# A change to a kernel

A Trainium2 kernel in raw Bass. Each change is traced through the code before it is run; then its result is given, and at the end why.

## The inputs

From the reference program:

~~~python
kernel_name = 'mk_decoder_postln_d1_seqx_r4_7f85cb'
~~~

The reference program's inputs, by name, type and shape:

~~~text
x: float32 [4, 512, 256]
ctx_1024: float32 [4, 1601, 256]
L0_attn_W_in: float32 [1024, 256]
L0_attn_conv_w: float32 [512, 1, 4]
L0_attn_conv_b: float32 [512]
L0_attn_W_x: float32 [48, 512]
L0_attn_W_dt: float32 [512, 16]
L0_attn_b_dt: float32 [512]
L0_attn_A_log: float32 [512, 16]
L0_attn_D: float32 [512]
L0_attn_W_out: float32 [256, 512]
L0_xattn_g1: float32 [256]
L0_xattn_b1: float32 [256]
L0_xattn_g2: float32 [256]
L0_xattn_b2: float32 [256]
L0_xattn_Wq: float32 [256, 1024]
L0_xattn_Wkv: float32 [256, 2048]
L0_xattn_Wout: float32 [1024, 256]
L0_ffn_router_w: float32 [8, 256]
L0_ffn_expert_bias: float32 [8]
L0_ffn_w1: float32 [8, 512, 256]
L0_ffn_w3: float32 [8, 512, 256]
L0_ffn_w2: float32 [8, 256, 512]
L0_ffn_sw1: float32 [2, 512, 256]
L0_ffn_sw3: float32 [2, 512, 256]
L0_ffn_sw2: float32 [2, 256, 512]
~~~

## The kernel

This version passes the check below. Parts that the changes do not touch are left out, as marked.

~~~python
from contextlib import ExitStack
import concourse.bass as bass
from concourse import mybir
F32 = mybir.dt.float32
F32R = mybir.dt.float32r
BF16 = mybir.dt.bfloat16
ALU = mybir.AluOpType
ACT = mybir.ActivationFunctionType
AX_X = mybir.AxisListType.X
P = 128
B, S, DM = 4, 512, 256
TT = S // P
KD = DM // P
EPS = 1e-5
DI, NS, DC, DTR = 512, 16, 4, 16
CT = DI // P
BATCHES = [B - 1] + list(range(B - 1))
KEPT = {}
def mamba(nc, *given):
# ... lines 20 to 26 stand in the diff
    for i in range(B):
        passing += [("t", i + 1, k) for k in range(KD)] if i + 1 < B else []
# ... lines 29 to 34 left out
    kept_bc = nc.dram_tensor("m_kept_bc", (B, NS, 2 * S), F32, kind="Internal").ap()
    KEPT.update(x=x, dtu=kept_dtu, y=kept_y, z=kept_z, bc=kept_bc, w_out_t=w_out_t)
    with ExitStack() as ctx:
        def sb(name, shape, dt=F32):
            return ctx.enter_context(nc.sbuf_tensor(name, shape, dt))
        def sem(name):
            return ctx.enter_context(nc.semaphore(name))
        ring = ctx.enter_context(nc.psum_tensor("m_ring", [P, 4, 512], F32))
# ... lines 43 to 62 left out
        x_loaded = sem("m_x_loaded")
        x_in_free = sem("m_x_in_free")
        consts_set = sem("m_consts_set")
# ... lines 66 to 71 left out
        dve_step = sem("m_dve_step")
# ... lines 73 to 82 left out
        bc_kept = sem("m_bc_kept")
# ... lines 84 to 91 left out
        var_ready = sem("m_var_ready")
# ... lines 93 to 97 left out
        def bank(what):
            return ring[:, place[what] % 4]
# ... lines 100 to 104 left out
        def _(sp):
# ... lines 106 to 114 left out
            for i in range(B + 1):
# ... lines 116 to 124 left out
                if i == 1:
                    for j, v in enumerate(gammas):
                        sp.dma_start(gb[:, j], v).then_inc(gammas_loaded, 16)
                    src = ctx_rows[BATCHES[0]]
                    sp.dma_start(rows[:, 0:CTX_T - 1], src[0:(CTX_T - 1) * P].rearrange("(t p) d -> p t d", p=P)
                                 ).then_inc(rows_loaded, 16)
                    sp.dma_start(rows[0:CL, CTX_T - 1], src[(CTX_T - 1) * P:LC]).then_inc(rows_loaded, 16)
                if b >= 0:
# ... lines 133 to 138 stand in the diff
                if 0 <= b < B - 1:
                    sp.wait_ge(dt_ready, b + 1)
# ... lines 141 to 143 left out
                if 0 <= b < B - 1:
                    sp.wait_ge(y0_ready, b + 1)
                    sp.dma_start(kept_y[b], y0[:].rearrange("p c s -> p (c s)")).then_inc(y0_kept, 16)
            sp.wait_ge(z_kept, 16 * (B - 1))
            sp.wait_ge(bc_kept, 32 * B)
            sp.wait_ge(y0_kept, 16 * (B - 1))
            sp.wait_ge(dt_kept, 16 * (B - 1))
# ... lines 151 to 156 stand in the diff
            nc.gpsimd.memset(wdt[:], 0.0).then_inc(consts_set, 1)
            nc.gpsimd.memset(ident[:], 0.0)
            nc.gpsimd.memset(xs_pad[:], 0.0).then_inc(consts_set, 1)
            pool.wait_ge(consts_set, 2)
# ... lines 161 to 239 left out
        def _(dve):
            dve.wait_ge(consts_set, 3)
            dve.wait_ge(w_loaded, 16 * 7)
            steps = [0]
            def step(ins):
                steps[0] += 1
                ins.then_inc(dve_step, 1)
                dve.wait_ge(dve_step, steps[0])
            def convolve(i, j):
                if j == 0 and i > 0:
                    dve.wait_ge(xs_ready, i * CT)
                for c in range(CT):
# ... lines 252 to 254 left out
                    if j == 0:
                        ins = nc.vector.tensor_scalar(cv[:, c], tap, w, None, ALU.mult)
                    else:
# ... lines 258 to 263 stand in the diff
                dve.wait_ge(xd_full, b + 1)
                if b > 0:
                    dve.wait_ge(bc_kept, 32 * b)
# ... lines 267 to 276 left out
            def finish_dt(b):
# ... lines 278 to 284 left out
                nc.vector.tensor_tensor(dt, ew[:], relu_dt[:], ALU.add).then_inc(dt_ready, 1)
                dve.wait_ge(dt_ready, b + 1)
# ... lines 287 to 298 stand in the diff
                    r = CL if t == CTX_T - 1 else P
                    ins = nc.vector.bn_aggr(mv[0:r, t], stats[0:r, t])
                step(ins)
                nc.vector.tensor_scalar(mv[:, 0:CTX_T, 1], mv[:, 0:CTX_T, 1], EPS, None, ALU.add).then_inc(var_ready, 1)
            dve.wait_ge(a_set, 1)
            step(nc.vector.tensor_scalar(a_neg[:], a_neg[:], -1.0, None, ALU.mult))
            for i in range(B + 1):
                b = i - 1
                if i < B:
# ... lines 308 to 315 stand in the diff
                    clip_dt(b)
                if i == B - 1:
# ... lines 318 to 328 left out
            def wait_bank(what):
                if place[what] >= 4:
                    pe.wait_ge(front_read, place[what] - 3)
# ... lines 332 to 379 left out
H, DH, LC = 16, 64, 1601
HG = 4
NH = B * H
NG = H // HG
GW = HG * DH
KV = LC + S
KVP = KV + KV % 2
KT = -(-KV // P)
KL = KV - (KT - 1) * P
CTX_T = -(-LC // P)
CL = LC - (CTX_T - 1) * P
KC = [(c, min(512, KVP - c)) for c in range(0, KVP, 512)]
KTAIL = KC[-1][1]
VB = [(2 * i, 2) for i in range(7)] + [(14, 1), (15, 1), (16, 1)]
NT = CTX_T + TT
PREP = [(2 * i, 2, P, 2 * i * P) for i in range(CTX_T // 2)] + [(CTX_T - 1, 1, CL, (CTX_T - 1) * P)]
# ... lines 396 to 399 left out
FX = 4
FS = 4
V_EARLY = 6
NX = TT * (len(KC) - 1) + 1
NU = CT * NS
U_STEP = 2.85
def beside(g):
    at = {kt: [] for kt in range(KT)}
# ... lines 408 to 417 left out
    if j % 2 == 1 and more:
        at[0].append(("Q", (g + 1) // 2, 0))
        for i in range(len(KC)):
            at[1 + i].append(("K", (g + 1) // 2, i))
    if j == HG - 1 and more:
        for i in range(V_EARLY):
            at[6 + 2 * i if i < 5 else 15].append(("V", (g + 1) // HG, i))
# ... lines 425 to 430 stand in the diff
        at[15].append(("G", b + 1, 0))
        for t in range(CTX_T):
            at[t].append(("S", b + 1, t))
# ... lines 434 to 452 left out
LAG_H, LAG_C = 2, 3
N_CTX = CTX_T // 2 + 1
# ... lines 455 to 461 stand in the diff
        early += [("V", 0, i - 1)] if 0 <= i - 1 < V_EARLY else []
        early += [("K", 0, i // 2 - 1)] if i in (2, 4, 6) else []
    steps = [[] for _ in range(NU + 16)]
    for u in range(NU):
        steps[u].append(("D", 0, u))
        steps[u + LAG_H].append(("H", 0, u))
# ... lines 468 to 496 stand in the diff
        def sb(name, shape, dt=F32):
            return ctx.enter_context(nc.sbuf_tensor(name, shape, dt))
        def sem(name):
            return ctx.enter_context(nc.semaphore(name))
        carry = sb("a_carry", [P, 2, CT, S])
        y = sb("a_y", [P, CT, S])
        bc_gate = sb("a_bc", [P, CT, S])
        shared = sb("a_shared", [P, CTX_T * DM + 2 * TT * DM])
        wt = sb("a_wt", [P, 6, KD, GW], F32R)
        rows = shared[:, 0:CTX_T * DM].rearrange("p (t d) -> p t d", d=DM)
        ident = sb("a_ident", [P, P])
        a_neg = sb("a_aneg", [P, CT, NS])
        gb = sb("a_gb", [P, 4, KD])
        stats = sb("a_stats", [P, NT, 6])
# ... lines 511 to 518 stand in the diff
        ring = ctx.enter_context(nc.psum_tensor("a_ring", [P, 2, 512], F32))
        kvh = sb("a_kvh", [P, KD, KVP], F32R)
        kvl = sb("a_kvl", [P, KD, KVP], F32R)
# ... lines 522 to 527 left out
        early = sb("a_early", [P, 6 * S + 2 * KVP + 32])
        vals = sb("a_vals", [P, KT * HG, DH + 1])
        o_sb = sb("a_osb", [P, 2, S])
        wo_sb = sb("a_wo", [P, 2, HG, DM + 1])
        lat = shared[:, CTX_T * DM:CTX_T * DM + TT * DM].rearrange("p (t d) -> p t d", d=DM)
        turned = shared[:, CTX_T * DM + TT * DM:].rearrange("p (i k n) -> p i k n", i=2, k=KD)
        bc = bc_gate[:].rearrange("p (i j) s -> p i j s", j=2)
        gate = bc_gate[:]
# ... lines 536 to 546 stand in the diff
        rinv = sb("a_rinv", [P, TT])
# ... lines 548 to 556 stand in the diff
        ring_full = sem("a_ring_full")
        ring_high = sem("a_ring_high")
        ring_free = [sem(f"a_ring_free{i}") for i in range(2)]
        turned_ready = sem("a_turned_ready")
        turned_high = sem("a_turned_high")
        turned_low = sem("a_turned_low")
# ... lines 563 to 572 left out
        var_ready = sem("a_var_ready")
        rstd_ready = sem("a_rstd_ready")
        rows_ready = sem("a_rows_ready")
        dve_step = sem("a_dve_step")
        x_loaded = sem("a_x_loaded")
        w_out_loaded = sem("a_w_out_loaded")
# ... lines 579 to 591 stand in the diff
        dbx_ready = sem("a_dbx_ready")
        scanned = sem("a_scanned")
        seen_ready = sem("a_seen_ready")
        y_added = sem("a_y_added")
        gated = sem("a_gated")
# ... lines 597 to 599 left out
        def of(g):
            return 0 if g % 2 == 0 else 1 + g // 2 % 2
# ... lines 602 to 613 stand in the diff
            return st[:, c % 2]
        def p_of(k):
            return carry[:, k // 2, 2 + k % 2]
        def x1_rows(b, t):
            return x1[:, BATCHES[b] * TT + t]
# ... lines 619 to 628 left out
        def wait_inputs_free(engine, b, u, r=2):
# ... lines 630 to 641 left out
        def _(sp):
            wo_src = wo.rearrange("(h p) d -> p h d", p=DH)
            def load_rows(b):
                sp.wait_ge(y_added, b * NU)
                src = ctx_rows[BATCHES[b]]
# ... lines 647 to 649 left out
            def load_wo(n):
                sp.dma_start(wo_sb[0:DH, n % 2, :, 0:DM], wo_src[:, n % NG * HG:(n % NG + 1) * HG]).then_inc(wo_loaded, 16)
            def load_first(m):
                pair, n = divmod(m, NS)
                if m >= 4:
                    wait_multiplied(sp, 0, 2 * (m - 4) + 1)
                sp.dma_start(bc_first[m % 4].rearrange("p i s -> p (i s)"),
                             KEPT["bc"][BATCHES[0], n].partition_broadcast(P)).then_inc(first_loaded[m % 4], 16)
# ... lines 658 to 670 left out
            def load_batch(b):
                sp.wait_ge(ring_full, AT["P", b - 1, TT - 1] + 1)
                sp.dma_start(y[:].rearrange("p c s -> p (c s)"), KEPT["y"][BATCHES[b]]).then_inc(y_loaded, 16)
                sp.wait_ge(turned_low, b * len(PREP))
                src = KEPT["dtu"][BATCHES[b]]
                for c in range(2):
# ... lines 677 to 694 stand in the diff
                if g > 1:
                    sp.wait_ge(st_full, (g - 1) * KT)
                own = slice(0, DH) if g % 2 == 0 else slice(DH, P)
                sp.dma_start(k_one[g % 2][0:DH, :].bitcast(F32), keys_of(g)[own, :].bitcast(F32)
                             ).then_inc(kone_loaded[g % 2], 16)
            def load_weights(n):
                sp.wait_ge(ring_full, AT["K", 2 * n - 1, len(KC) - 1] + 1)
                sp.dma_start(wt[:].rearrange("p i k n -> p (i k n)").bitcast(F32), w_dram[n % NG]).then_inc(w_loaded, 16)
                if n > 1:
# ... lines 704 to 709 stand in the diff
                    slot = h * KT + kt
                    if kt == (1 if g % 2 == 0 else 8) and g + 1 < NH:
# ... lines 712 to 725 left out
        def _(pool):
            nc.gpsimd.memset(kvh[:, :, KV:KVP].bitcast(F32), 0.0)
# ... lines 728 to 757 stand in the diff
                        nc.gpsimd.tensor_tensor(dbx_first[:, u % FX], dtu_of(0, c, 1), bc_first[u // 2 % 4][:, 0],
                                                ALU.mult).then_inc(dbx_pool, 1)
# ... lines 760 to 796 left out
            for g in range(NH):
                for kt in range(KT):
                    for what in BESIDE[g][kt]:
# ... lines 800 to 803 left out
                        elif what in POW:
                            make_rstd(what)
# ... lines 806 to 813 stand in the diff
                act.wait_ge(ring_full, AT[what] + 1)
                if c < N_CTX:
                    made = turned_first(what)
# ... lines 817 to 824 stand in the diff
                first = 0 if t < CTX_T else 2
                for k in range(KD):
                    a = nc.scalar.activation(turned[:, c % 2, k, 0:n * r], ring[:, bank(what), k * 2 * P:k * 2 * P + n * r],
                                             ACT.Identity, bias=gb[:, first + 1, k:k + 1], scale=gb[:, first, k:k + 1])
# ... lines 829 to 835 stand in the diff
                act.wait_ge(ring_full, AT[what] + 1)
                if kind == "Q":
                    if n == 0:
                        act.wait_ge(ring_full, AT["P", 0, TT - 1] + 1)
# ... lines 840 to 849 left out
                a.then_inc(ring_high, 1)
            def decays(b, u):
                if b == 0:
                    pair, n, c = first_unit(u)
# ... lines 854 to 862 stand in the diff
                if u == 0:
                    act.wait_ge(dtu_loaded, 48 * b)
                nc.scalar.activation(inputs(b, u)[0], dtu_of(b, c, 0), ACT.Exp,
                                     scale=a_neg[:, c, n:n + 1]).then_inc(decay_ready, 1)
            def turn_row(g):
                act.wait_ge(row_full, g + 1)
                nc.scalar.activation(qm[of(g)][DH:DH + 1, :], mx[0:1, 1, :], ACT.Copy, scale=-1.0).then_inc(row_done, 1)
            def make(what):
                if what in HIGH:
# ... lines 872 to 877 stand in the diff
                    decays(*what[1:])
# ... lines 879 to 898 left out
                        make(what)
# ... lines 900 to 910 stand in the diff
                dve.wait_ge(dve_step, steps[0])
# ... lines 912 to 927 left out
            def latent_sums(b):
# ... lines 929 to 931 left out
                for t in range(TT):
                    s = nc.vector.bn_aggr(mv[:, CTX_T + t], stats[:, CTX_T + t])
# ... lines 934 to 956 stand in the diff
                t, n, r, col = PREP[i]
                if i == 0 and b > 0:
                    dve.wait_ge(rstd_ready, POW["A", b, 1] + 1)
                if t == CTX_T:
                    dve.wait_ge(rstd_ready, POW["L", b, 0] + 1)
                for j in range(t, t + n):
                    if j < CTX_T:
                        src = dst = rows[0:r, j]
                    else:
                        src, dst = x1_rows(b, j - CTX_T), lat[:, j - CTX_T]
# ... lines 967 to 982 stand in the diff
                    dve.wait_ge(dbx_ready, late(b, u) + 1)
# ... lines 984 to 986 left out
                nc.vector.tensor_tensor_scan(state_of(b, u), dA, dB, 0.0, ALU.mult, ALU.add).then_inc(scanned, 1)
# ... lines 988 to 998 stand in the diff
                    dve.wait_ge(x_loaded, 16 * B)
                dve.wait_ge(ring_full, AT[what] + 1)
                nc.vector.tensor_tensor(x1_rows(b, t), x1_rows(b, t), ring[:, bank(what), 0:DM],
                                        ALU.add).then_inc(ring_free[bank(what)], 1)
            def low_rows(what):
                t, n, r, col = PREP[what[2]]
# ... lines 1005 to 1007 left out
                    o = nc.vector.tensor_tensor(kvl[:, :, col:col + n * r], turned_first(("T",) + what[1:]),
                                                kvh[:, :, col:col + n * r].bitcast(F32), ALU.subtract)
                    o.then_inc(turned_low, 1)
                    dve.wait_ge(turned_low, c + 1)
                    dve.sem_inc(ring_free[bank(("T",) + what[1:])], 1)
# ... lines 1013 to 1015 left out
            def low(what):
# ... lines 1017 to 1031 left out
                else:
                    t, w = VB[i]
                    r = tile_rows(t)
                    made = ring[0:r, k, 0:w * GW].rearrange("p (a d) -> p a d", d=DH)
# ... lines 1036 to 1051 left out
            def add_out(what):
# ... lines 1053 to 1056 left out
                row = x1_rows(g // H, t)
# ... lines 1058 to 1069 left out
            def norm_rows(b, what):
                dve.wait_ge(rstd_ready, POW[what] + 1)
                for t in range(TT):
                    s = nc.vector.tensor_scalar(x1_rows(b, t), x1_rows(b, t), end_mv[:, t, 0:1], end_rstd[:, t:t + 1],
                                                ALU.subtract, ALU.mult)
# ... lines 1075 to 1087 stand in the diff
                elif kind == "S":
                    row_stats(what)
                elif kind == "A":
# ... lines 1091 to 1119 left out
            for what in AFTER:
                make(what)
# ... lines 1122 to 1131 stand in the diff
                if b > 0:
                    pe.wait_ge(rows_ready, TT + (b - 1) * len(PREP) + i + 1)
                elif i >= N_CTX:
                    pe.wait_ge(rows_ready, t + n - CTX_T)
                wait_bank(what)
                for k in range(KD):
                    for j in range(n):
                        src = rows[0:r, t + j] if t < CTX_T else lat[:, t + j - CTX_T]
# ... lines 1140 to 1142 left out
            def product(out, lh, ll, rh, rl):
                terms = [(x, y, k) for x, y in ((lh, rh), (lh, rl), (ll, rh)) for k in range(KD)]
                for j, (x, y, k) in enumerate(terms):
                    mm = nc.tensor.matmul(out, x(k), y(k), start=(j == 0), stop=(j == len(terms) - 1))
                return mm
            def project(what):
                kind, n, i = what
                k0 = bank(what)
                if kind == "Q":
                    if n % (H // 2) == 0:
                        pe.wait_ge(turned_low, (n // (H // 2) + 1) * len(PREP))
                    if n > 0 and n % 2 == 0:
                        pe.wait_ge(w_loaded, 16 * (n // 2))
# ... lines 1156 to 1162 stand in the diff
                    c, w = KC[i]
                    mm = product(ring[:, k0, 0:w], *[lambda k, m=m: m[:, k, n % 2 * P:(n % 2 + 1) * P] for m in (wkh, wkl)],
                                 *[lambda k, m=m: m[:, k, c:c + w] for m in (kvh, kvl)])
                else:
                    t, w = VB[i]
                    r = tile_rows(t)
                    for j in range(w):
                        c = (t + j) * P
                        mm = product(ring[0:r, k0, j * GW:(j + 1) * GW],
# ... lines 1172 to 1177 stand in the diff
                elif i == 0:
                    wait_evicted(pe, ("Q", g // 2, 0))
                if i % TT == 0:
                    wait_evicted(pe, ("K", g // 2, i // TT))
# ... lines 1182 to 1215 left out
            def project_out(what):
# ... lines 1217 to 1222 left out
                nc.tensor.matmul(ring[:, bank(what), 0:DM + 1], o_sb[0:DH + 1, g % 2, t * P:(t + 1) * P],
                                 wo_sb[0:DH + 1, g // HG % 2, g % HG], start=True, stop=True).then_inc(ring_full, 1)
            def sum_state(u):
# ... lines 1226 to 1237 stand in the diff
                elif kind == "X":
                    row_scores(what[1], what[2])
                elif kind == "M":
# ... lines 1241 to 1245 left out
                elif kind == "T":
                    turn(what)
# ... lines 1248 to 1254 stand in the diff
                if s >= 2:
                    pe.wait_ge(exp_done, s - 1)
# ... lines 1257 to 1286 left out
E, NSH, TOPK, HID = 8, 2, 2, 512
MT = HID // P
NTILE = B * TT
SLOTS = B * S * TOPK // P + E - 1
# ... lines 1291 to 1293 left out
def experts(nc, router_t, expert_bias, w1_t, w3_t, w2_t, x2, out):
    x2_dram = nc.dram_tensor("e_x2_dram", (NTILE * P, DM), F32, kind="Internal").ap()
    y_dram = nc.dram_tensor("e_y_dram", (SLOTS * P, DM), F32, kind="Internal").ap()
    with ExitStack() as ctx:
        def sb(name, shape, dt=F32):
            return ctx.enter_context(nc.sbuf_tensor(name, shape, dt))
        def sem(name):
            return ctx.enter_context(nc.semaphore(name))
        ps_h = ctx.enter_context(nc.psum_tensor("e_h", [P, 2, 2, 512], F32))
        ps_o = ctx.enter_context(nc.psum_tensor("e_o", [P, TT, 512], F32))
# ... lines 1304 to 1310 left out
        gate = sb("e_gate", [P, 2, S])
        with nc.sbuf_tensor("e_gh", [P, MT, S], F32R) as gh, nc.sbuf_tensor("e_gl", [P, MT, S], F32R) as gl:
# ... lines 1313 to 1321 left out
        ident = sb("e_ident", [P, P])
# ... lines 1323 to 1340 left out
        index = sb("e_index", [P, SLOTS], U32)
        stats = sb("e_stats", [P, NTILE, 6])
        mv = sb("e_mv", [P, NTILE, 2])
        rstd = sb("e_rstd", [P, NTILE])
        half = sb("e_half", [P, TT])
# ... lines 1346 to 1350 left out
        before, ones, keep = [spare[:, 5376 + i * P:5376 + (i + 1) * P] for i in range(3)]
        early = spare[:, 5760:5760 + SLOTS * E].rearrange("p (j e) -> p j e", e=E)
        above = gate[:].rearrange("p r s -> p (r s)").rearrange("p (t e j) -> p t e j", e=E, j=E)
        small = [raw[:, i * P:(i + 1) * P] for i in range(8)]
        logits, rank = [s.rearrange("p (t e) -> p t e", e=E) for s in small[6:8]]
# ... lines 1356 to 1368 left out
        consts_set = sem("e_consts_set")
        first_loaded = [sem(f"e_first_loaded{j}") for j in range(3)]
# ... lines 1371 to 1380 left out
        dve_step = sem("e_dve_step")
# ... lines 1382 to 1406 left out
        var_ready = sem("e_var_ready")
        rstd_ready = sem("e_rstd_ready")
# ... lines 1409 to 1559 left out
            def step(ins):
                steps[0] += 1
                ins.then_inc(dve_step, 1)
                dve.wait_ge(dve_step, steps[0])
# ... lines 1564 to 1954 left out
def decoder(nc, t, out):
    with nc.sbuf_tensor("rows", [P, B * TT, DM], F32) as x:
# ... lines 1957 to 1972 left out
~~~

## The check

Each version is built for the chip and then run in the instruction-level simulator with its race detector on. The run must end, and the outputs must be finite and agree with the reference within bounds. A version can fail by a data race, a semaphore race, a deadlock, NaN or inf, wrong values, a read of memory that it has not written, or a refusal by the build. The simulator fills memory that was never written with NaN and refuses most reads of bytes that still belong to an earlier tile.

## Change 1, to the kernel above

~~~diff
--- before.py
+++ after.py
@@ -20,7 +20,7 @@
     KEPT["given"] = given
 def prepare(nc, ctx_rows, gammas, wq, wkv, w_dram, held):
     x, w_in_t, conv_w, conv_b, w_x_t, w_dt_t, b_dt, a_log, d_skip, w_out_t, x1 = KEPT["given"]
-    carry, y0, zs, rows, wt, ident, a_neg, gb, stats, mv, rstd, half = held
+    carry, y0, zs, rows, wt, ident, a_neg, gb, stats, mv, rstd, half, fetched = held
     dt, du = carry[:, 0], carry[:, 1]
     XD = DTR + 2 * NS
     passing = [("t", 0, k) for k in range(KD)] + [("x", 0, c) for c in range(CT)]
@@ -133,6 +133,11 @@
                     sp.wait_ge(xd_ready, b + 1)
                     sp.dma_start(kept_bc[b, :, 0:S], xdf[DTR:DTR + NS, :]).then_inc(bc_kept, 16)
                     sp.dma_start(kept_bc[b, :, S:2 * S], xdf[DTR + NS:DTR + 2 * NS, :]).then_inc(bc_kept, 16)
+                if b == B - 1:
+                    sp.wait_ge(bc_kept, 32 * B)
+                    for n, (place_of, loaded) in enumerate(fetched):
+                        sp.dma_start(place_of.rearrange("p i s -> p (i s)"), kept_bc[b, n].partition_broadcast(P)
+                                     ).then_inc(loaded, 16)
                 if i < B - 1:
                     wait_read(sp, ("z", i, CT - 1))
                     sp.dma_start(kept_z[i], zs[:].rearrange("p c s -> p (c s)")).then_inc(z_kept, 16)
@@ -151,6 +156,8 @@
             sp.wait_ge(du_kept, 16 * (B - 1))
             sp.wait_ge(gammas_loaded, 16 * 4)
             sp.wait_ge(w_stored, 16 * NG)
+            for place_of, loaded in fetched:
+                sp.wait_ge(loaded, 16)
         @block.gpsimd
         def _(pool):
             nc.gpsimd.memset(wx[:], 0.0)
@@ -258,6 +265,8 @@
                         ins = nc.vector.scalar_tensor_tensor(cv[:, c], tap, w, cv[:, c], ALU.mult, ALU.add)
                     if j == DC - 1:
                         ins.then_inc(conv_done, 1)
+                    if j == 0 and i == B - 1:
+                        context_stats(c)
                 if j < DC - 1:
                     step(ins)
             def keep_xd(b):
@@ -287,12 +296,11 @@
                 if b > 0:
                     dve.wait_ge(du_kept, 16 * b)
                 nc.vector.tensor_tensor(du, dt, xs[:, b % 2], ALU.mult).then_inc(du_ready, 1)
-            def context_stats():
+            def context_stats(c):
                 dve.wait_ge(rows_loaded, 32)
-                for t in range(CTX_T):
+                for t in range(c * CTX_T // CT, (c + 1) * CTX_T // CT):
                     r = CL if t == CTX_T - 1 else P
-                    ins = nc.vector.bn_stats(stats[0:r, t], rows[0:r, t])
-                step(ins)
+                    nc.vector.bn_stats(stats[0:r, t], rows[0:r, t])
             def context_sums():
                 dve.wait_ge(consts_set, 4)
                 for t in range(CTX_T):
@@ -308,8 +316,6 @@
                     convolve(i, 0)
                 if b >= 0:
                     keep_xd(b)
-                if i == B - 1:
-                    context_stats()
                 if i < B:
                     convolve(i, 1)
                 if b >= 0:
@@ -425,6 +431,9 @@
     if g > 0:
         for t in range(TT):
             at[6 + t].append(("O", g - 1, t))
+    else:
+        for t in range(TT):
+            at[4 + t].append(("j", 0, t))
     if following and h == 12:
         for t in range(TT):
             at[10 + t].append(("P", b + 1, t))
@@ -455,7 +464,9 @@
 def first_unit(u):
     pair, rest = divmod(u, 2 * NS)
     return pair, rest // 2, 2 * pair + rest % 2
-def first(after_high, after_out):
+BY_DVE = [u for u in range(NU) if u % 2 == 0 or u % 8 == 3]
+BY_POOL = [u for u in range(NU) if u not in BY_DVE]
+def first(engine):
     early = []
     for i in range(N_CTX + 1):
         early += [("T", 0, i)] if i < N_CTX else []
@@ -468,29 +479,50 @@
         steps[u + LAG_C].append(("C", 0, u))
     for q in range(2):
         steps[(q + 1) * 2 * NS + LAG_C].append(("Y", 0, q))
-    for i, what in enumerate(early):
-        at = i * (NU - 2) // len(early)
-        steps[at + (after_out if what[0] in "VK" else after_high if what[0] == "T" else 0)].append(what)
+    room = {"T": 13, "V": 10, "K": 13}
+    at, all_room = 0, sum(room[what[0]] for what in early)
+    for what in early:
+        step = at * (NU - 2) // all_room
+        at += room[what[0]]
+        later = {"PE": 0, "ACT": 1 if what[0] == "T" else 2, "DVE": 3}[engine]
+        steps[step + later].append(what)
         if what[0] == "T":
-            steps[at + after_out].append(("U",) + what[1:])
+            steps[step + later + (engine == "ACT")].append(("h",) + what[1:])
+            steps[step + later].append(("U",) + what[1:])
     made = [x for one in steps for x in one]
-    for t in range(TT + 2):
+    for t in range(TT + 1):
         made += [("P", 0, t), ("g", 0, t)] if t < TT else []
-        made += [("j", 0, t - 1), ("l", 0, t - 1)] if 0 <= t - 1 < TT else []
-        made += [("n", 0, t - 2)] if 0 <= t - 2 < TT else []
+        made += [("n", 0, t - 1)] if t > 0 else []
     for i in range(N_CTX, len(PREP)):
-        made += [("T", 0, i)] + ([("U", 0, i - 1)] if i > N_CTX else [])
-    made += [("U", 0, len(PREP) - 1), ("1", 0, 0), ("Q", 0, 0)]
+        made += [("T", 0, i), ("h", 0, i)] + ([("U", 0, i - 1), ("q", 0, i - 1)] if i > N_CTX else [])
+    made += [("U", 0, len(PREP) - 1), ("1", 0, 0)] + ([("Q", 0, 0)] if engine != "DVE" else [])
     for i in range(NX):
+        if engine == "DVE" and i in (8, 12):
+            made += [("K", 0, 1 + i // 4)]
         made += [("X", 0, i)]
-        made += [("K", 0, 3 + i // 4)] if i in (3, 7) else []
-    return made + [("M", 0, 0)]
-BEFORE, BEFORE_ACT, BEFORE_DVE = first(0, 0), first(1, 2), first(0, 3)
+        if engine != "DVE" and i in (3, 7):
+            made += [("K", 0, 3 + i // 4)]
+    return made + ([("Q", 0, 0)] if engine == "DVE" else []) + [("M", 0, 0)]
+BEFORE, BEFORE_ACT, BEFORE_DVE = first("PE"), first("ACT"), first("DVE")
 AFTER = [("O", NH - 1, t) for t in range(TT)] + [("E", B - 1, 0), ("F", B - 1, 0)]
 MADE = BEFORE + [x for g in range(NH) for kt in range(KT) for x in BESIDE[g][kt]] + AFTER
 AT = {x: i for i, x in enumerate(x for x in MADE if x[0] in "QKVOTP")}
+def ring_banks():
+    bank, rank, seen, others = {}, {}, [0, 0], 0
+    for what in AT:
+        if what not in BEFORE:
+            k = others % 2
+            others += 1
+        elif what[0] == "P":
+            k = 1 - what[2] % 2
+        else:
+            k = 1 if what[0] == "T" and what[2] >= N_CTX or what[0] == "K" and what[2] >= 3 else 0
+        bank[what], rank[what] = k, seen[k]
+        seen[k] += 1
+    return bank, rank
+BANK, RANK = ring_banks()
 HIGH = {x: i for i, x in enumerate(x for x in MADE if x[0] in "QK")}
-POW = {x: i for i, x in enumerate(x for x in MADE if x[0] in "EGLgl" or x[0] == "A" and x[2] == 1)}
+POW = {x: i for i, x in enumerate(x for x in MADE if x[0] in "EGLg" or x[0] == "A" and x[2] == 1)}
 def attention(nc, ctx_rows, g1, b1, g2, b2, wq, wkv, wo, x1):
     w_dram = nc.dram_tensor("a_w_split", (NG, P, 6 * KD * GW), F32, kind="Internal").ap()
     with ExitStack() as ctx:
@@ -511,8 +543,11 @@
         mv = sb("a_mv", [P, NT, 2])
         rstd = sb("a_rstd", [P, NT])
         half = sb("a_half", [P, NT])
+        halves = shared[:, CTX_T * DM:].rearrange("p (h i s) -> p h i s", h=2, i=2)
+        first_loaded = [sem(f"a_first_loaded{i}") for i in range(4)]
         prepare(nc, ctx_rows, (g1, b1, g2, b2), wq, wkv, w_dram,
-                (carry, y, bc_gate, rows, wt, ident, a_neg, gb, stats, mv, rstd, half))
+                (carry, y, bc_gate, rows, wt, ident, a_neg, gb, stats, mv, rstd, half,
+                 [(halves[:, i], first_loaded[i]) for i in range(2)]))
         st = ctx.enter_context(nc.psum_tensor("a_st", [P, 2, 512], F32))
         ps_o = ctx.enter_context(nc.psum_tensor("a_o", [P, 2, 512], F32))
         mx = ctx.enter_context(nc.psum_tensor("a_mx", [P, 2, 512], F32))
@@ -536,11 +571,10 @@
         parts = lambda t, at, n: t[:, at * S:(at + n) * S].rearrange("p (i s) -> p i s", s=S)
         decay, dbx, state, dtu_two = [parts(shared, 2 * i, 2) for i in range(3)] + [parts(shared, 6, 4)]
         w_out = shared[:, 8 * S:10 * S].rearrange("p (c d) -> p c d", d=DM)
-        dbx_first, state_first, bc_early = parts(early, 0, FX), parts(early, FX, FS), parts(early, FX + FS + 2, 4)
+        dbx_first, state_first, bc_early = parts(early, 0, FX), parts(early, FX, FS), parts(early, FX + FS + 2, 2)
         w_out_first = early[:, (FX + FS) * S:(FX + FS + 2) * S].rearrange("p (c d) -> p c d", d=DM)
-        bc_first = [bc_early[:, 0:2], bc_early[:, 2:4], o_sb[:],
-                    shared[:, CTX_T * DM:CTX_T * DM + 2 * S].rearrange("p (i s) -> p i s", s=S)]
-        decay_first, dtu_bank = [mx[:, 0], mx[:, 1], ps_o[:, 1]], ps_o[:, 0]
+        bc_first = [halves[:, 0], halves[:, 1], bc_early, o_sb[:]]
+        decay_first, dtu_bank = [mx[:, 0], mx[:, 1], ring[:, 1]], [ps_o[:, 0], ps_o[:, 1]]
         maxes = sb("a_maxes", [P, len(KC), TT])
         m_all = sb("a_mall", [P, TT], F32R)
         ident_r = sb("a_identr", [P, P], F32R)
@@ -548,9 +582,12 @@
         end_stats = sb("a_estats", [P, TT, 6])
         end_mv = sb("a_emv", [P, TT, 2])
         end_rstd = sb("a_erstd", [P, TT])
+        both_var = sb("a_bvar", [P, TT, 2])
+        both_rstd = sb("a_brstd", [P, TT, 2])
         wqh, wql, wkh, wkl, wvh, wvl = [wt[:, i] for i in range(6)]
         consts_set = sem("a_consts_set")
         ones_set = sem("a_ones_set")
+        wo_cleared = sem("a_wo_cleared")
         w_loaded = sem("a_w_loaded")
         wo_loaded = sem("a_wo_loaded")
         rows_loaded = sem("a_rows_loaded")
@@ -579,13 +616,11 @@
         y_loaded = sem("a_y_loaded")
         dtu_loaded = sem("a_dtu_loaded")
         bc_loaded = [sem(f"a_bc_loaded{i}") for i in range(2)]
-        first_loaded = [sem(f"a_first_loaded{i}") for i in range(4)]
         gate_loaded = sem("a_gate_loaded")
         dtu_turned = sem("a_dtu_turned")
         q_first = sem("a_q_first")
         dbx_dve = sem("a_dbx_dve")
         dbx_pool = sem("a_dbx_pool")
-        sums_out = sem("a_sums_out")
         seen_pool = sem("a_seen_pool")
         summed = sem("a_summed")
         decay_ready = sem("a_decay_ready")
@@ -602,12 +637,12 @@
         def tile_rows(kt):
             return KL if kt == KT - 1 else P
         def bank(what):
-            return AT[what] % 2
+            return BANK[what]
         def turned_first(what):
             t, n, r, col = PREP[what[2]]
             return ring[:, bank(what)].rearrange("p (k s) -> p k s", k=KD)[:, :, 0:n * r]
         def wait_evicted(engine, what):
-            engine.wait_ge(ring_free[bank(what)], AT[what] // 2 + 1)
+            engine.wait_ge(ring_free[bank(what)], RANK[what] + 1)
         def mx_bank(g, i):
             return (st if g == 0 and i % 4 >= 2 else mx)[:, i % 2]
         def sums(c):
@@ -677,18 +712,16 @@
                     sp.dma_start(carry[:, :, c], src[c].rearrange("p (i s) -> p i s", i=2)).then_inc(dtu_loaded, 16)
                 sp.dma_start(dtu_two.rearrange("p (c i) s -> p c (i s)", i=2), src[2:4].rearrange("c p n -> p c n")
                              ).then_inc(dtu_loaded, 16)
-            for m in range(4):
+            for m in range(2, 2 * NS):
                 load_first(m)
-            sp.dma_start(w_out_first, KEPT["w_out_t"].rearrange("(c p) d -> p c d", p=P)).then_inc(w_out_loaded, 16)
-            sp.wait_ge(ones_set, 1)
-            load_wo(0)
-            for b in range(B):
-                sp.dma_start(x1[:, BATCHES[b] * TT:(BATCHES[b] + 1) * TT],
-                             KEPT["x"][BATCHES[b]].rearrange("(t p) d -> p t d", p=P)).then_inc(x_loaded, 16)
-            for m in range(4, 2 * NS):
-                load_first(m)
+                if m == 6:
+                    sp.dma_start(w_out_first, KEPT["w_out_t"].rearrange("(c p) d -> p c d", p=P)).then_inc(w_out_loaded, 16)
+                if m in (8, 10, 12, 14):
+                    b = m // 2 - 4
+                    sp.dma_start(x1[:, BATCHES[b] * TT:(BATCHES[b] + 1) * TT],
+                                 KEPT["x"][BATCHES[b]].rearrange("(t p) d -> p t d", p=P)).then_inc(x_loaded, 16)
             def copy_keys(g):
-                wait_evicted(sp, ("K", g // 2, len(KC) - 1))
+                sp.wait_ge(ring_high, HIGH["K", g // 2, len(KC) - 1] + 1)
                 if g < 2:
                     sp.wait_ge(w_out_loaded, 16)
                     sp.wait_ge(ring_full, AT["P", 0, TT - 1] + 1)
@@ -704,6 +737,8 @@
                     sp.wait_ge(ring_full, AT["O", HG * (n - 1) - 1, TT - 1] + 1)
                 load_wo(n)
             copy_keys(0)
+            sp.wait_ge(ones_set, 2)
+            load_wo(0)
             for g in range(NH):
                 b, h = divmod(g, H)
                 for kt in range(KT):
@@ -728,30 +763,28 @@
             nc.gpsimd.memset(kvl[:, :, KV:KVP].bitcast(F32), 0.0)
             nc.gpsimd.memset(vals[:, :, DH:DH + 1], 1.0).then_inc(consts_set, 1)
             def set_ones():
-                pool.wait_ge(ring_full, AT["P", 0, TT - 1] + 1)
-                pool.wait_ge(rstd_ready, POW["l", 0, TT - 1] + 1)
+                pool.wait_ge(turned_low, len(PREP))
                 for i in range(2):
                     s = nc.gpsimd.memset(k_one[i][DH:DH + 1, :].bitcast(F32), 1.0)
                 s.then_inc(ones_set, 1)
-                pool.wait_ge(ones_set, 2)
+                nc.gpsimd.memset(wo_sb[DH:DH + 1], 0.0)
+                nc.gpsimd.memset(wo_sb[0:DH, :, :, DM:DM + 1], 0.0).then_inc(wo_cleared, 1)
+                pool.wait_ge(wo_cleared, 1)
+                nc.gpsimd.memset(wo_sb[DH:DH + 1, :, :, DM:DM + 1], 1.0).then_inc(ones_set, 1)
             def make_rstd(what):
                 pool.wait_ge(var_ready, POW[what] + 1)
                 if what[0] == "A":
                     nc.gpsimd.tensor_tensor(rstd[:, 0:CTX_T], mv[:, 0:CTX_T, 1], half[:, 0:CTX_T],
                                             ALU.pow).then_inc(rstd_ready, 1)
                 elif what[0] == "g":
-                    t = what[2]
-                    nc.gpsimd.tensor_tensor(end_rstd[:, t:t + 1], end_mv[:, t, 1:2], half[:, 0:1], ALU.pow).then_inc(rstd_ready, 1)
-                elif what[0] == "l":
-                    t = CTX_T + what[2]
-                    nc.gpsimd.tensor_tensor(rstd[:, t:t + 1], mv[:, t, 1:2], half[:, 0:1], ALU.pow).then_inc(rstd_ready, 1)
+                    nc.gpsimd.tensor_tensor(both_rstd[:, what[2]], both_var[:, what[2]], half[:, 0:2], ALU.pow).then_inc(rstd_ready, 1)
                 elif what[0] == "L":
                     nc.gpsimd.tensor_tensor(rstd[:, CTX_T:], mv[:, CTX_T:, 1], half[:, 0:TT], ALU.pow).then_inc(rstd_ready, 1)
                 else:
                     nc.gpsimd.tensor_tensor(end_rstd[:], end_mv[:, :, 1], half[:, 0:TT], ALU.pow).then_inc(rstd_ready, 1)
             def times_b(b, u):
                 if b == 0:
-                    if u % 2 == 1:
+                    if u in BY_POOL:
                         pair, n, c = first_unit(u)
                         wait_inputs_free(pool, 0, u, FX)
                         wait_first_loaded(pool, u)
@@ -806,8 +839,11 @@
             make_rstd(("E", B - 1, 0))
         @block.scalar
         def _(act):
-            nc.scalar.activation(ident_r[:], ident[:], ACT.Copy).then_inc(consts_set, 1)
-            nc.scalar.activation(dtu_bank, carry[:, 1, 0], ACT.Copy).then_inc(dtu_turned, 1)
+            def copy_dtu(c):
+                if c >= 2:
+                    act.wait_ge(dbx_dve, sum(first_unit(u)[2] == c - 2 or u < 2 * NS - 2 for u in BY_DVE if u < 2 * NS))
+                nc.scalar.activation(dtu_bank[c % 2], carry[:, 1, c], ACT.Copy).then_inc(dtu_turned, 1)
+            copy_dtu(0)
             def turn(what):
                 t, n, r, col = PREP[what[2]]
                 c = what[1] * len(PREP) + what[2]
@@ -817,8 +853,6 @@
                     for k in range(KD):
                         a = nc.scalar.activation(made[:, k], made[:, k], ACT.Identity, bias=gb[:, 1, k:k + 1], scale=gb[:, 0, k:k + 1])
                     a.then_inc(turned_ready, 1)
-                    act.wait_ge(turned_ready, c + 1)
-                    nc.scalar.activation(kvh[:, :, col:col + n * r], made, ACT.Copy).then_inc(turned_high, 1)
                     return
                 if c >= N_CTX + 2:
                     act.wait_ge(turned_low, c - 1)
@@ -829,7 +863,20 @@
                 a.then_inc(turned_ready, 1)
                 act.wait_ge(turned_ready, c + 1)
                 act.sem_inc(ring_free[bank(what)], 1)
-                nc.scalar.activation(kvh[:, :, col:col + n * r], turned[:, c % 2, :, 0:n * r], ACT.Copy).then_inc(turned_high, 1)
+                if what[1] > 0:
+                    turned_rows_high(what)
+            def turned_rows_high(what):
+                t, n, r, col = PREP[what[2]]
+                c = what[1] * len(PREP) + what[2]
+                act.wait_ge(turned_ready, c + 1)
+                src = turned_first(("T",) + what[1:]) if c < N_CTX else turned[:, c % 2, :, 0:n * r]
+                nc.scalar.activation(kvh[:, :, col:col + n * r], src, ACT.Copy).then_inc(turned_high, 1)
+            def values(what):
+                t, w = VB[what[2]]
+                act.wait_ge(ring_full, AT[what] + 1)
+                nc.scalar.activation(vals[:, t * HG:(t + w) * HG, 0:DH],
+                                     ring[:, bank(what), 0:w * GW].rearrange("p (a d) -> p a d", d=DH),
+                                     ACT.Copy).then_inc(ring_free[bank(what)], 1)
             def high(what):
                 kind, n, i = what
                 k = bank(what)
@@ -854,9 +901,12 @@
                     wait_inputs_free(act, 0, u, FD)
                     nc.scalar.activation(decay_first[u % FD], dtu_of(0, c, 0), ACT.Exp,
                                          scale=a_neg[:, c, n:n + 1]).then_inc(decay_ready, 1)
+                    if u == 1:
+                        copy_dtu(1)
+                        nc.scalar.activation(ident_r[:], ident[:], ACT.Copy).then_inc(consts_set, 1)
                     if u == 2 * NS - 1:
-                        act.wait_ge(dbx_dve, NS)
-                        nc.scalar.activation(dtu_bank, carry[:, 1, 2], ACT.Copy).then_inc(dtu_turned, 1)
+                        copy_dtu(2)
+                        copy_dtu(3)
                     return
                 n, c = divmod(u, CT)
                 wait_inputs_free(act, b, u)
@@ -872,6 +922,10 @@
                     high(what)
                 elif what[0] == "T":
                     turn(what)
+                elif what[0] == "h":
+                    turned_rows_high(what)
+                elif what[0] == "V" and what in BEFORE:
+                    values(what)
                 elif what[0] == "M":
                     turn_row(what[1])
                 elif what[0] == "D":
@@ -900,11 +954,7 @@
             copy_o(NH - 1)
         @block.vector
         def _(dve):
-            nc.vector.memset(wo_sb[DH:DH + 1], 0.0)
-            nc.vector.memset(wo_sb[0:DH, :, :, DM:DM + 1], 0.0).then_inc(dve_step, 1)
-            dve.wait_ge(dve_step, 1)
-            nc.vector.memset(wo_sb[DH:DH + 1, :, :, DM:DM + 1], 1.0).then_inc(ones_set, 1)
-            steps = [1]
+            steps = [0]
             def step(ins):
                 steps[0] += 1
                 ins.then_inc(dve_step, 1)
@@ -934,23 +984,21 @@
                 step(s)
                 nc.vector.tensor_scalar(mv[:, CTX_T:, 1], mv[:, CTX_T:, 1], EPS, None, ALU.add).then_inc(var_ready, 1)
             def tile_var(what):
-                kind, b, t = what
-                src = x1_rows(b, t)
-                to_stats, to_mv = (end_stats[:, t], end_mv[:, t]) if kind == "g" else (stats[:, CTX_T + t], mv[:, CTX_T + t])
-                if kind == "g":
-                    wait_evicted(dve, ("P", b, t))
-                step(nc.vector.bn_stats(to_stats, src))
-                step(nc.vector.bn_aggr(to_mv, to_stats))
-                nc.vector.tensor_scalar(to_mv[:, 1:2], to_mv[:, 1:2], EPS, None, ALU.add).then_inc(var_ready, 1)
+                b, t = what[1:]
+                wait_evicted(dve, ("P", b, t))
+                step(nc.vector.bn_stats(end_stats[:, t], x1_rows(b, t)))
+                step(nc.vector.bn_aggr(end_mv[:, t], end_stats[:, t]))
+                nc.vector.tensor_scalar(both_var[:, t, 0:1], end_mv[:, t, 1:2], EPS, None, ALU.add)
+                nc.vector.tensor_scalar(both_var[:, t, 1:2], end_mv[:, t, 1:2], 1.0 + EPS, EPS * EPS, ALU.mult,
+                                        ALU.add).then_inc(var_ready, 1)
             def tile_normal(what):
                 kind, b, t = what
                 row = x1_rows(b, t)
                 if kind == "j":
+                    step(nc.vector.tensor_scalar(row, row, end_mv[:, t, 0:1], both_rstd[:, t, 0:1], ALU.subtract, ALU.mult))
+                else:
                     dve.wait_ge(rstd_ready, POW["g", b, t] + 1)
-                    step(nc.vector.tensor_scalar(row, row, end_mv[:, t, 0:1], end_rstd[:, t:t + 1], ALU.subtract, ALU.mult))
-                else:
-                    dve.wait_ge(rstd_ready, POW["l", b, t] + 1)
-                    nc.vector.tensor_scalar(lat[:, t], row, mv[:, CTX_T + t, 0:1], rstd[:, CTX_T + t:CTX_T + t + 1],
+                    nc.vector.tensor_scalar(lat[:, t], row, end_mv[:, t, 0:1], both_rstd[:, t, 1:2],
                                             ALU.subtract, ALU.mult).then_inc(rows_ready, 1)
             def normalised(what):
                 b, i = what[1:]
@@ -967,16 +1015,20 @@
                     s = nc.vector.tensor_scalar(dst, src, mv[0:r, j, 0:1], rstd[0:r, j:j + 1], ALU.subtract, ALU.mult)
                 s.then_inc(rows_ready, 1)
             def times_b_first(u):
-                if u % 2 == 0:
-                    dve.wait_ge(dtu_turned, u // (2 * NS) + 1)
+                if u in BY_DVE:
+                    pair, n, c = first_unit(u)
+                    dve.wait_ge(dtu_turned, c + 1)
                     wait_first_loaded(dve, u)
                     wait_inputs_free(dve, 0, u, FX)
-                    nc.vector.tensor_tensor(dbx_first[:, u % FX], dtu_bank, bc_first[u // 2 % 4][:, 0],
+                    nc.vector.tensor_tensor(dbx_first[:, u % FX], dtu_bank[c % 2], bc_first[u // 2 % 4][:, 0],
                                             ALU.mult).then_inc(dbx_dve, 1)
             def scan(b, u):
                 dve.wait_ge(decay_ready, unit(b, u) + 1)
                 if b == 0:
-                    dve.wait_ge(dbx_dve if u % 2 == 0 else dbx_pool, u // 2 + 1)
+                    if u in BY_DVE:
+                        dve.wait_ge(dbx_dve, BY_DVE.index(u) + 1)
+                    else:
+                        dve.wait_ge(dbx_pool, BY_POOL.index(u) + 1)
                     if u >= FS:
                         dve.wait_ge(summed, u - FS + 1)
                 else:
@@ -988,11 +1040,7 @@
             def gate_first(q):
                 dve.wait_ge(summed, (q + 1) * 2 * NS)
                 for c in (2 * q, 2 * q + 1):
-                    s = nc.vector.tensor_tensor(y[:, c], sums(c), y[:, c], ALU.add)
-                s.then_inc(sums_out, 1)
-                dve.wait_ge(sums_out, q + 1)
-                for c in (2 * q, 2 * q + 1):
-                    nc.vector.tensor_tensor(y[:, c], y[:, c], gate[:, c], ALU.mult).then_inc(gated, 1)
+                    nc.vector.tensor_tensor(y[:, c], sums(c), gate[:, c], ALU.mult).then_inc(gated, 1)
             def add_mamba(what):
                 b, t = what[1:]
                 if t == 0:
@@ -1075,13 +1123,15 @@
                 step(s)
             def make(what):
                 kind = what[0]
+                if kind == "V" and what in BEFORE:
+                    return
                 if kind in "QKV":
                     low(what)
                 elif kind == "X":
                     row_max(what[1], what[2])
                 elif kind == "O":
                     add_out(what)
-                elif kind in "gl":
+                elif kind == "g":
                     tile_var(what)
                 elif kind in "jn":
                     tile_normal(what)
@@ -1122,10 +1172,9 @@
         @block.tensor
         def _(pe):
             pe.wait_ge(consts_set, 2)
-            pe.wait_ge(ones_set, 1)
             def wait_bank(what):
-                if AT[what] >= 2:
-                    pe.wait_ge(ring_free[bank(what)], AT[what] // 2)
+                if RANK[what] >= 1:
+                    pe.wait_ge(ring_free[bank(what)], RANK[what])
             def turn(what):
                 b, i = what[1:]
                 t, n, r, col = PREP[i]
@@ -1156,7 +1205,9 @@
                 elif n == 0 and what in BEFORE:
                     pe.wait_ge(turned_low, i + 1 if kind == "V" else 2 * i + 2 if i < 3 else len(PREP))
                 wait_bank(what)
-                if kind == "Q":
+                if kind == "Q" and n == 0:
+                    mm = queries(len(PREP) - 1)
+                elif kind == "Q":
                     mm = product(ring[:, k0], *[lambda k, w=w: w[:, k, n % 2 * P:(n % 2 + 1) * P] for w in (wqh, wql)],
                                  *[lambda k, w=w: w[:, k, LC:KV] for w in (kvh, kvl)])
                 elif kind == "K":
@@ -1172,6 +1223,14 @@
                                      *[lambda k, m=m: m[:, k, c:c + r] for m in (kvh, kvl)],
                                      *[lambda k, m=m: m[:, k] for m in (wvh, wvl)])
                 mm.then_inc(ring_full, 1)
+            def queries(i):
+                t, n, r, col = PREP[i]
+                pe.wait_ge(turned_low, i + 1)
+                if i == N_CTX:
+                    wait_bank(("Q", 0, 0))
+                return product(ring[:, bank(("Q", 0, 0)), col - LC:col - LC + n * r],
+                               *[lambda k, w=w: w[:, k, 0:P] for w in (wqh, wql)],
+                               *[lambda k, w=w: w[:, k, col:col + n * r] for w in (kvh, kvl)])
             def row_scores(g, i):
                 if i == 0 and g == 0:
                     pe.wait_ge(q_first, 1)
@@ -1226,12 +1285,16 @@
                 wait_multiplied(pe, 0, u)
                 pair, n, c = first_unit(u)
                 if u == 2 * NS:
-                    pe.wait_ge(sums_out, 1)
-                nc.tensor.matmul(sums(c), ident[:], state_first[:, u % FS], start=(n == 0), stop=(n == NS - 1)).then_inc(summed, 1)
+                    pe.wait_ge(gated, 2)
+                if n == 0:
+                    nc.tensor.matmul(sums(c), ident[:], y[:, c], start=True, stop=False)
+                nc.tensor.matmul(sums(c), ident[:], state_first[:, u % FS], start=False, stop=(n == NS - 1)).then_inc(summed, 1)
             def make(what):
                 kind = what[0]
                 if kind in "QKV":
                     project(what)
+                elif kind == "q":
+                    queries(what[2])
                 elif kind == "C":
                     if what[1] == 0:
                         sum_state(what[2])
@@ -1248,7 +1311,8 @@
             def scores(g, kt):
                 s, r = g * KT + kt, tile_rows(kt)
                 if s == 0:
-                    pe.wait_ge(ones_set, 2)
+                    pe.wait_ge(ones_set, 1)
+                    wait_evicted(pe, ("Q", 0, 0))
                 if kt == 0:
                     pe.wait_ge(row_done, g + 1)
                     pe.wait_ge(kone_loaded[g % 2], 16 * (g // 2 + 1))
~~~

### Trace

1. Diff in order.
- `prepare` takes `fetched`. On `b == B - 1`, SP copies `kept_bc[b, 0..1]` into two new `halves` of `shared`.
- `context_stats` is split over the four `c` of `convolve(B-1, 0)` and loses its `step`.
- `beside(0)` gains `("j",0,t)` at kt 4..7.
- `first(engine)` reschedules the early work. New items are `h` and `q`; `l` goes.
- `BANK`/`RANK` replace `AT % 2`.
- `bc_first`, `decay_first` and `dtu_bank` move.
- `both_var` and `both_rstd` are new.
- The `wo_sb` memsets move from DVE to Pool.
- SP load order changes, and `copy_keys` waits on `ring_high`.
- B products are split `BY_DVE`/`BY_POOL`.
- ACT takes over early V, and `h` is separate from T.
- y enters `sums` by matmul, and `sums_out` goes.
- Q is projected in parts.

2. Prefetch. `CTX_T` = 13 and `shared` ends with 2*4*256 = 2048 columns, so `halves` is [P,2,2,512], exactly that tail. `prepare` holds only `rows`, columns 0:3328. Is the batch right? `BATCHES[0]` = 3 = B-1, and m = 0,1 give n = 0,1. SP waits `bc_kept >= 128`, the full count of eight DMAs, before reading DRAM. `load_first` then starts at m=2, so each `first_loaded` slot still counts 16 per use. The end waits in `prepare` cover completion.

3. `context_stats`: t ranges 0-2, 3-5, 6-8, 9-12 cover 13 tiles. For c=3 the bn_stats come after `ins`, and `step(ins)` marks the older conv instruction, so that step does not cover them. Does bn_aggr read stale stats? `convolve(i, 1)` runs before `context_sums`, and its `step` sits on a later DVE instruction that DVE waits for; the queue is strict FIFO. That step closes it.

4. Buffers sharing `halves`. `lat` is halves[0] and `turned` is halves[1]. The first `lat` write is `n`, after P. P consumes gated y, and gating waits `summed` 32 and 64, which follows every scan and C product. The last users, m=28 and 29, are therefore finished. `bc_early` occupies columns 5120:6144 of 7332 in `early`.

5. `dtu_bank`. BY_DVE below 32 is 16 evens plus 3, 11, 19, 27 = 20. `copy_dtu(2)` at u=31 waits 20: everything through u=30, which is every c=0 reader. `copy_dtu(3)` waits 19: through u=28, and the last c=1 DVE reader is 27. DVE at u=3 waits `dtu_turned` 2, which ACT makes at u=1 without needing PE. At u=35 c=3 and the wait is 4. No cycle appears. `scan` uses `BY_DVE.index` and `BY_POOL.index`, which match issue order on each engine.

6. `decay_first[2]` is now ring bank 1. Who else uses bank 1 early? T0..6, V0..5, K0..2 all get bank 0, and the first bank-1 tenant is P0. P needs gated y, hence all scans. No PSUM collision there.

7. Single-bank early schedule. Rooms sum to 7*13 + 6*10 + 3*13 = 190. PE steps: T0 0, T1 4, V0 8, T2 11, V1 15, K0 19, T3 23 ... V5 54, K2 57. T and K are freed by DVE at +3, V by ACT at +2; the gap after T or K is at least 4, after V at least 3. Can PE at step 4 wait for DVE step 3 while DVE waits for PE? scan(u) needs `summed >= u-3`, unit u-4, whose C is at PE step u-1. That precedes it. T on ACT is at +1 and `h` at +2, and DVE's U at +3 reads after `turned_high`. V_i needs `turned_low` i+1: V1 at 15, U1 at 7. K1 needs 4: U3 at 26, K1 at 38. K2 needs 6: U5 at 45, K2 at 57. All progress.

8. `RANK`. Each tenant frees once: early T by `low_rows`, later T by ACT, early V by `values` (DVE returns at once), P, K, Q, O and later V by DVE. PE's `wait_bank` serialises tenants of one bank, so increments from ACT and DVE on one `ring_free` cannot be swapped. Bank 1 runs P0, P2, latent T's, K3, K4; bank 0 ends P1, P3, Q.

9. Scores phase. PE runs X0-3, K3, X4-7, K4, X8... K4 waits for K3 to be freed; DVE frees it after X7, which PE issued earlier. X12 needs K3 evicted, done before X8 on DVE. X16 needs K4 evicted, done before DVE's X12. Q's low part comes last on DVE. PE's X0 waits `q_first`, whose increment is left out; if DVE's `low` gave it this would hang. The printed `high` has a special wait for n == 0, and the new `wait_evicted(pe, ("Q", 0, 0))` in `scores` covers the low part. This remains a small unknown.

10. Q parts. `queries(N_CTX)` waits for bank 0 and writes from column 0 on; the last part, inside `project`, increments `ring_full` once. Its start clears written bits of the whole bank, but the PSUM page of the Trainium skill states that only bits are cleared, and the earlier columns are a closed group. The data stay.

11. y matmul. At n == 0, start=True with `y[:, c]`, then the states with start=False; c and c+1 lie in different `st` banks, so no group clears another. At u=32 `gated >= 2` precedes the write, and DVE's Y 0 sits in step 35 after scan 35, which needs summed 32. This is reachable. `gate_first` overwrites y only after the matmuls finished. The result (y + sum)*gate is unchanged.

12. Norm. First norm r = (v+e)^-1/2; the second has variance v/(v+e), so the product is (v + ev + e²)^-1/2. The code forms v*(1+EPS)+EPS², which agrees. `j` runs at g=0 kt 4..7; O of g=0 runs at g=1 kt 6+, later on DVE. `n` already waited for every `g`. `end_mv` is next needed by `G`, at h == 12, kt 15.

13. `wo_sb`. Row 64 is zeroed, `wo_cleared` is waited, then the ones go in; the same Q7 core owns row 64. SP waits `ones_set` 2 before `load_wo(0)`. `set_ones` waits `turned_low` full, which follows DVE's P adds and so PE's last reads of `early`. PE waits `ones_set` 1 in `scores`. `steps = [0]` matches the removed DVE increment.

14. `copy_keys` now waits for the high part only. `k_one` receives `keys_of(g)`; its definition is left out, but ACT's high write is what a bitcast copy of keys would need. `x_loaded` totals 64 from m = 8..14, and `w_out_first` loads at m=6; both come before P without a wait cycle.

15. Weighing. No printed line yields a fault. The riskiest new access is PE's ring bank 1 over ACT's decay slot, closed by gated y needing all scans. Next is the reordered Q low part, which rests on the unseen `q_first`. The forecast is a pass, with residual risk of a hang or race in unseen lines.

Verdict before the run: it passes the check (chance of passing: 77 in 100).

### Result

The version passed the check.

## Why change 1 passed

A near version deadlocked:

~~~text
DeadlockException: Deadlock detected!
simulate(): machine quiescent with 53 timeline(s) still parked — deadlock:
  core 0 I-1316: parked on SemWait { wait: SyncWait { sync_type: semaphore, id: 184, ant_name: Some("a_scanned"), wait_mode: sem_ge_imm, wait_value: Some(3), wait_reg: None }, receive_overhead_ns: 8 }
  core 0 I-13924: parked on SemWait { wait: SyncWait { sync_type: semaphore, id: 141, ant_name: Some("a_consts_set"), wait_mode: sem_ge_imm, wait_value: Some(2), wait_reg: None }, receive_overhead_ns: 29 }
[cut]
~~~

From that version to this one:

~~~diff
--- before.py
+++ after.py
@@ -904,5 +904,4 @@
                     if u == 1:
                         copy_dtu(1)
-                    if u == 2:
                         nc.scalar.activation(ident_r[:], ident[:], ACT.Copy).then_inc(consts_set, 1)
                     if u == 2 * NS - 1:
~~~

The easiest place to break is the start of ACT and PE. PE opens with `pe.wait_ge(consts_set, 2)`. One increment comes from Pool's memset of `vals`; the other is ACT's `ident_r` copy. The change moves that copy from the head of ACT's stream into `decays`, under `if u == 1:`.

`first("ACT")` puts T0 at step 0 + 1, behind D of u = 1. ACT's `turn` for T0 waits `ring_full` for PE's first transpose, which PE cannot issue before `consts_set` is 2. With the copy under `u == 1`, it comes before that wait in ACT's queue, so PE is released first.

The near version put it under `if u == 2:`, behind T0. ACT then waits for PE's T0 and PE waits for ACT's copy, a cycle in the code's own order. The message prints the wait on `a_consts_set` for 2, which matches PE's opening wait. The other printed wait, `a_scanned` for 3, is likely downstream: the third scan needs the decay of u = 2, which ACT never reaches. ACT's own parked entry is not in the printed part. Both are simulator runs; the chip was not run.

The bank reuse also holds: P0, the first bank-1 tenant, needs gated `y`, hence all scans that read `decay_first`.

The trace in hindsight. The forecast was right. Steps 5 to 7 carried it, with bank and step counts that recount correctly (20 and 19 waits, room 190, T1 at 4, K2 at 57). The trace missed the tightest point: no step mentions the moved `ident_r` copy or `consts_set`, although step 5 looks at the same `u == 1` branch and step 7 places T on ACT at +1. Its finding of no cycle was therefore incomplete. Step 7 and step 11's "after scan 35" rest on left-out lines that place the scan in D or H; H of step 35 is u = 33. Step 9's doubt about `q_first` rested on a left-out increment; the pass settles that it does not hang in the simulator.

To carry over. When a copy that feeds another engine's opening wait is moved into a scheduled stream, check that it still stands before the first item there that waits for that other engine, counting the schedule's step offsets.
